# A change to a kernel

A Trainium2 kernel in Tile. Each change is traced through the code before it is run; then its result is given, and at the end why.

## The inputs

From the reference program:

~~~python
kernel_name = 'mk_flamingo_gated_d2_seqx_r4_41f237'
~~~

The reference program's inputs, by name, type and shape:

~~~text
x: float32 [2, 1024, 256]
ctx_1024: float32 [2, 77, 256]
fside_BxSxS2_0: float32 [2, 1024, 77]
g_xattn: float32 [2]
g_ffn: float32 [2]
L0_xattn_w_q: float32 [256, 256]
L0_xattn_w_k: float32 [256, 256]
L0_xattn_w_v: float32 [256, 256]
L0_xattn_w_o: float32 [256, 256]
L0_ffn_w1: float32 [1024, 256]
L0_ffn_w2: float32 [256, 1024]
L1_xattn_Wq: float32 [256, 256]
L1_xattn_bq: float32 [256]
L1_xattn_Wk: float32 [256, 256]
L1_xattn_bk: float32 [256]
L1_xattn_Wv: float32 [256, 256]
L1_xattn_bv: float32 [256]
L1_xattn_Wo: float32 [256, 256]
L1_xattn_bo: float32 [256]
L1_xattn_distance_scaling: float32 []
L1_ffn_router_w: float32 [8, 256]
L1_ffn_router_b: float32 [8]
L1_ffn_w1: float32 [8, 256, 1024]
L1_ffn_b1: float32 [8, 1024]
L1_ffn_w2: float32 [8, 1024, 256]
L1_ffn_b2: float32 [8, 256]
L1_ffn_gamma: float32 [256]
L1_ffn_beta: float32 [256]
~~~

## The kernel

This version passes the check below. Parts that the changes do not touch are left out, as marked.

~~~python
from contextlib import ExitStack
import concourse.bass as bass
import concourse.tile as tile
from concourse import mybir
from concourse.bass import ds
from concourse.masks import make_identity
from concourse._compat import with_exitstack
F32 = mybir.dt.float32
BF16 = mybir.dt.bfloat16
AF = mybir.ActivationFunctionType
ALU = mybir.AluOpType
AX = mybir.AxisListType
PSUM = bass.MemoryType.PSUM
P = 128
B, S, D = 2, 1024, 256
SK = 77
H, HD = 16, 16
FF = 1024
NT = B * S // P
G = 4
NG = NT // G
GT = G * P
KT = D // P
HH = H // KT
HK = HH * SK
QK = HK // 2
CH = [P, P, P, P, HK - 4 * P]
NC5 = len(CH)
NF = FF // P
EPS = 1e-5
QSCALE = HD ** -0.5
ROUND = 1.5 * 2.0 ** 23
def bc(ap, axis, n):
    u = ap.unsqueeze(axis)
    shape = list(u.shape)
    shape[axis] = n
    return u.to_broadcast(shape)
LEAVE = 2
SHARE = True
OFFSET = (
    (-20, -100, -44, -108),
    (140, -96, 126, 101),
    (-31, -21, 466, 18),
    (0, 2, -307, -124),
)
SLACK = 20.0
PATIENCE = 0.0
PASSES = 6
LAG = {"PE": 0.2, "DVE": 0.1, "ACT": 0.14, "POOL": 0.1, "DMA": 2.0}
TABLE = 1.3
class Lazy:
    def __init__(self, pool, shape, dtype, name, bufs, within=None, leave=0):
        self.pool, self.shape, self.dtype, self.name, self.bufs = pool, shape, dtype, name, bufs
        self.tile = None
        self.within, self.leave = within, leave
    @property
    def ap(self):
        if self.tile is None:
            self.tile = self.pool.tile(
                self.shape, self.dtype, name=self.name, tag=self.name, bufs=self.bufs
            )
        return self.tile
class Part:
    def __init__(self, tile, part):
        self.tile, self.part = tile, part
        self.shape = tile.shape[:1] + tile.shape[2:]
    @property
    def ap(self):
        return self.tile.ap[:, self.part]
class Set:
    def __init__(self, size):
        self.size = size
class Step:
    def __init__(self, n, engine, cost, fn, table, stage, slack):
        self.n, self.engine, self.cost, self.fn = n, engine, cost, fn
        self.table, self.stage, self.slack = table, stage, slack
        self.after, self.before, self.tiles, self.new = set(), set(), [], []
class Plan:
    def __init__(self):
        self.steps, self.stage = [], (0, 0)
        self.touched = {}
        self.users = {}
    def on(self, engine):
        def add(cost, fn, reads, writes, table=None, slack=False):
            self.add(engine, cost, fn, reads, writes, table, slack)
        return add
    def add(self, engine, cost, fn, reads, writes, table=None, slack=False):
        s = Step(len(self.steps), engine, cost, fn, table, self.stage, slack)
        self.steps.append(s)
        for keys, write in ((reads, False), (writes, True)):
            for key in keys:
                tile, part = key if isinstance(key, tuple) else (key, None)
                if isinstance(tile, Part):
                    tile, part = tile.tile, tile.part
                if tile not in self.users:
                    self.users[tile] = set()
                    s.new.append(tile)
                if s not in self.users[tile]:
                    self.users[tile].add(s)
                    s.tiles.append(tile)
                parts = self.touched.setdefault(tile, {})
                for p, (writer, readers) in parts.items():
                    if p is None or part is None or p == part:
                        if writer:
                            s.after.add(writer)
                        if write:
                            s.after.update(readers)
                if write:
                    if part is None:
                        parts.clear()
                    parts[part] = [s, []]
                else:
                    parts.setdefault(part, [None, []])[1].append(s)
        s.after.discard(s)
        for a in s.after:
            a.before.add(s)
    def order(self, weight):
        todo = {s: len(s.after) for s in self.steps}
        ready = {e: [] for e in LAG}
        for s in self.steps:
            if not todo[s]:
                ready[s.engine].append((s, 0.0))
        free = dict.fromkeys(ready, 0.0)
        left = {t: len(u) for t, u in self.users.items()}
        slots, promised, begun, table, ends, done = {}, {}, set(), None, {}, []
        while len(done) < len(self.steps):
            best = None
            for e, waiting in ready.items():
                cand = []
                for s, at in waiting:
                    begin = max(at, free[e])
                    for t in s.new:
                        pool = slots.setdefault((id(t.pool), t.name), [0.0] * t.bufs)
                        kept = t.leave + promised.get((id(t.pool), t.name), 0)
                        if t.within not in begun:
                            short = len(pool) < kept + (t.within.size if t.within else 1)
                        else:
                            short = not pool
                        begin = float("inf") if short else max(begin, min(pool))
                    if begin < float("inf"):
                        cand.append((begin, s))
                if cand:
                    first = min(b for b, _ in cand)
                    pick = max(
                        (c for c in cand if c[0] <= first + PATIENCE),
                        key=lambda c: weight[c[1]] - c[0],
# ... lines 147 to 149 left out
                    if best is None or pick[0] < best[0]:
                        best = pick
            assert best is not None, "every step waits for a buffer"
            begin, s = best
            cost = s.cost
            if s.table and s.table != table:
                cost, table = cost + TABLE, s.table
            for t in s.new:
                key = id(t.pool), t.name
                slots[key].remove(min(slots[key]))
                if t.within:
                    more = -1 if t.within in begun else t.within.size - 1
                    promised[key] = promised.get(key, 0) + more
                    begun.add(t.within)
            end = begin + cost
            free[s.engine], ends[s] = end, end
            ready[s.engine] = [w for w in ready[s.engine] if w[0] is not s]
            done.append((begin, s))
            for t in s.tiles:
                left[t] -= 1
                if not left[t]:
                    slots[id(t.pool), t.name].append(
                        max(ends[u] + LAG[u.engine] for u in self.users[t])
                    )
            for b in sorted(s.before, key=lambda b: b.n):
                todo[b] -= 1
                if not todo[b]:
                    at = max(
                        ends[a] + (LAG[a.engine] if a.engine != b.engine else 0.0) for a in b.after
                    )
                    ready[b.engine].append((b, at))
        return done
    def back(self, weight):
        todo = {s: len(s.before) for s in self.steps}
        ready = {e: [(s, 0.0) for s in self.steps if s.engine == e and not todo[s]] for e in LAG}
        free, ends, table = dict.fromkeys(ready, 0.0), {}, None
        while len(ends) < len(self.steps):
            best = None
            for e, waiting in ready.items():
                if waiting:
                    first = min(max(at, free[e]) for _, at in waiting)
                    pick = max(
                        (s for s, at in waiting if max(at, free[e]) <= first),
                        key=lambda s: weight[s],
                    )
                    if best is None or first < best[0]:
                        best = first, pick
            begin, s = best
            ends[s] = free[s.engine] = begin + s.cost
            if s.table and s.table != table:
                ends[s] = free[s.engine] = begin + s.cost + TABLE
                table = s.table
            ready[s.engine] = [w for w in ready[s.engine] if w[0] is not s]
            for a in sorted(s.after, key=lambda a: a.n):
                todo[a] -= 1
                if not todo[a]:
                    at = max(
                        ends[b] + (LAG[a.engine] if a.engine != b.engine else 0.0) for b in a.before
                    )
                    ready[a.engine].append((a, at))
        return ends
    def best(self):
        rank, best = {}, None
        for s in reversed(self.steps):
            rank[s] = s.cost + LAG[s.engine] + max((rank[b] for b in s.before), default=0.0)
        weight = {
            s: rank[s] + OFFSET[s.stage[0]][s.stage[1]] - (SLACK if s.slack else 0.0)
            for s in self.steps
        }
        for _ in range(PASSES + 1):
            done = self.order(weight)
            end = max(begin + s.cost for begin, s in done)
            if best is None or end < best[0]:
                best = end, done
            weight = self.back({s: begin + s.cost for begin, s in done})
        return best[1]
    def issue(self):
        for _, s in sorted(self.best(), key=lambda d: d[0]):
            s.fn()
@with_exitstack
def tile_gated_cross_attention_stack(
    ctx: ExitStack,
    tc: tile.TileContext,
    x: bass.AP,
    ctxT: bass.AP,
# ... lines 235 to 250 left out
):
    nc = tc.nc
    cp = ctx.enter_context(tc.tile_pool(name="const", bufs=1))
    wk = ctx.enter_context(tc.tile_pool(name="work", bufs=2))
    sm = ctx.enter_context(tc.tile_pool(name="small", bufs=4))
    ps_sc = ctx.enter_context(tc.tile_pool(name="ps_sc", bufs=2, space=PSUM))
    ps_b = ctx.enter_context(tc.tile_pool(name="ps_b", bufs=4, space=PSUM))
    plan = Plan()
    pe, dve, act, pool = plan.on("PE"), plan.on("DVE"), plan.on("ACT"), plan.on("POOL")
    def lazy(pl, shape, dtype, name, bufs, within=None, leave=0):
        return Lazy(pl, shape, dtype, name, bufs, within, leave)
    stage_p = ctx.enter_context(tc.tile_pool(name="stage", bufs=2))
    def weight(name, src, pl=None):
        n = src.shape[0] // P
        t = lazy(pl or cp, [P, n, src.shape[1]], F32, name if pl is None else "staged", 1 if pl is None else 2)
        return t, src.rearrange("(k p) o -> p k o", p=P)
    def fetch(eng, t, src, cols=None):
        size = 4e-6
        for d in src.shape:
            size *= d
        plan.add(
            "DMA", size / 0.28, lambda: eng.dma_start(out=t.ap if cols is None else t.ap[cols], in_=src),
            (), [t if cols is None else (t, str(cols))],
        )
    def fetched(eng, name, shape, src):
        t = lazy(cp, shape, F32, name, 1)
        fetch(eng, t, src)
        return t
    def fetched_w(eng, name, src, pl=None):
        t, s = weight(name, src, pl)
        fetch(eng, t, s)
        return t
    ctx_sb = fetched(nc.sync, "ctx_sb", [P, KT, B, SK], ctxT.rearrange("(k p) b s -> p k b s", p=P))
    wk0_sb = fetched_w(nc.scalar, "wk0_sb", wkT0)
    x_t = x.rearrange("(t p) d -> p t d", p=P)
    xs = [[lazy(cp, [P, D], F32, f"x{t}", 1) for t in range(g * G, g * G + G)] for g in range(NG)]
    for j in range(G):
        fetch(nc.sync, xs[0][j], x_t[:, j, :])
    wq0_sb = fetched_w(nc.scalar, "wq0_sb", wqT0)
    wv0_sb = fetched_w(nc.scalar, "wv0_sb", wvT0)
    gates = lazy(cp, [P, 4], F32, "gates", 1)
    fetch(nc.scalar, gates, g_xattn.partition_broadcast(P), (slice(0, P), slice(0, 2)))
    fetch(nc.scalar, gates, g_ffn.partition_broadcast(P), (slice(0, P), slice(2, 4)))
# ... lines 294 to 310 left out
    bo_sb = fetched(nc.sync, "bo_sb", [P, D], bo.partition_broadcast(P))
    eb1_sb = fetched(nc.sync, "eb1_sb", [P, NF], eb1p[:, 0, :])
    eb2_sb = fetched(nc.sync, "eb2_sb", [P, D], eb2[0:1, :].partition_broadcast(P))
    gamma_sb = fetched(nc.sync, "gamma_sb", [P, D], gamma.partition_broadcast(P))
    beta_sb = fetched(nc.sync, "beta_sb", [P, D], beta.partition_broadcast(P))
    def const(name, shape, dtype, fn, cost, reads=()):
        t = lazy(cp, shape, dtype, name, 1)
        pool(cost, lambda: fn(t.ap), reads, [t])
        return t
    def band(t, pattern, width, cm):
        nc.gpsimd.memset(t, 1.0)
        nc.gpsimd.affine_select(
            out=t, in_=t, pattern=pattern, compare_op=ALU.is_ge, fill=0.0,
            base=0, channel_multiplier=cm,
        )
        nc.gpsimd.affine_select(
            out=t, in_=t, pattern=[[-s, n] for s, n in pattern], compare_op=ALU.is_ge, fill=0.0,
            base=width - 1, channel_multiplier=-cm,
        )
# ... lines 330 to 346 left out
    ident_b = const(
        "ident_b", [P, P], BF16, lambda t: nc.gpsimd.tensor_copy(t, ident.ap), 0.3, [ident]
    )
    ones = const("ones", [P, P], F32, lambda t: nc.gpsimd.memset(t, 1.0), 0.2)
    tiny_c = const("tiny_c", [P, 1], F32, lambda t: nc.gpsimd.memset(t, 1e-9), 0.1)
    def c_dve(n):
        return 0.09 + n / 960
    def c_act(n):
        return 0.09 + n / 1130
    def c_pool(n):
        return 0.24 + n / 512
    def stats(src, mv, j):
        st = lazy(sm, [P, 6], F32, "st", 4)
        dve(0.37, lambda: nc.vector.bn_stats(st.ap, src.ap), [src], [st])
        dve(0.09, lambda: nc.vector.bn_aggr(mv.ap[:, j, :], st.ap), [st], [(mv, j)])
    def new_moments():
        return lazy(sm, [P, G, 2], F32, "mv", 10)
    def inverse_std(mv):
        r = lazy(sm, [P, G], F32, "rstd", 4)
        def fn():
            nc.gpsimd.tensor_scalar(r.ap, mv.ap[:, :, 1], EPS, None, ALU.add)
            nc.gpsimd.tensor_tensor(r.ap, r.ap, minus_half.ap, ALU.pow)
        pool(1.36, fn, [mv, minus_half], [r])
        return r
    moments = {}
    def norm_group(g):
        mv = moments.pop(g)
        r = inverse_std(mv)
        xn, own = [], Set(G)
        for j in range(G):
            t = lazy(wk, [P, D], F32, "xn", 10, own)
            dve(
                0.55,
                lambda j=j, t=t: nc.vector.tensor_scalar(
                    t.ap, xs[g][j].ap, mv.ap[:, j, 0:1], r.ap[:, j : j + 1],
                    ALU.subtract, ALU.mult,
                ),
                [xs[g][j], mv, r], [t],
            )
            xn.append(t)
        return xn
    def bank(name, shape=(P, 512), dtype=F32):
        return lazy(ps_b, list(shape), dtype, "b", 4, None, LEAVE if plan.stage[0] == 3 else 0)
    def transposed_group(xn):
        xnT = lazy(wk, [P, KT, GT], F32, "xnT", 2)
        for k in range(KT):
            tr = bank("tr", (P, G, P))
            for j in range(G):
                pe(
                    0.15,
                    lambda j=j, k=k, tr=tr: nc.tensor.transpose(
                        tr.ap[:, j, :], xn[j].ap[:, k * P : (k + 1) * P], ident.ap
                    ),
                    [xn[j], ident], [(tr, j), (xnT, "held")],
                )
            act(
                c_act(GT),
                lambda k=k, tr=tr: nc.scalar.copy(
                    xnT.ap[:, k, :], tr.ap.rearrange("p g t -> p (g t)")
                ),
                [tr], [(xnT, k)],
            )
        return xnT
    def keys_setup(layer, wk_sb):
        kbd = lazy(cp, [P, KT, B, HH // 2, SK], F32, f"kbd{layer}", 1)
        for h in range(KT):
            pk = bank("pk")
            kT = lazy(wk, [P, B, SK], F32, "kT", 2)
            def mm(h=h, pk=pk):
                for k in range(KT):
                    nc.tensor.matmul(
                        pk.ap[:, : B * SK], wk_sb.ap[:, k, h * P : (h + 1) * P],
                        ctx_sb.ap[:, k].rearrange("p b s -> p (b s)"),
                        start=(k == 0), stop=(k == KT - 1),
                    )
            pe(0.6, mm, [wk_sb, ctx_sb], [pk])
            def copy(h=h, pk=pk, kT=kT):
                kT_f = kT.ap.rearrange("p b s -> p (b s)")
                if layer == 0:
                    nc.vector.tensor_copy(kT_f, pk.ap[:, : B * SK])
                else:
                    nc.vector.tensor_scalar(
                        kT_f, pk.ap[:, : B * SK], bk_sb.ap[:, h : h + 1], None, ALU.add
                    )
# ... lines 431 to 441 left out
    PIECES = ((0, 0), (1, 0), (1, 1), (2, 1), (2, 2), (3, 2), (3, 3), (4, 3))
    ORDER = (0, 2, 4, 6, 1, 3, 5, 7)
    def values_setup(layer, wv_sb):
        vbd = lazy(cp, [P, B, KT, len(PIECES), 32], F32, f"vbd{layer}", 1)
        for b in range(B):
            pn = bank("pn")
            v = lazy(wk, [SK, D], F32, "v", 2)
            def mm(b=b, pn=pn):
                for k in range(KT):
                    nc.tensor.matmul(
                        pn.ap[:SK, :D], ctx_sb.ap[:, k, b, :], wv_sb.ap[:, k, :],
                        start=(k == 0), stop=(k == KT - 1 and layer == 0),
                    )
                if layer == 1:
                    nc.tensor.matmul(
                        pn.ap[:SK, :D], ones.ap[0:1, :SK], bv_sb.ap, start=False, stop=True
                    )
# ... lines 459 to 477 left out
                def mask(b=b, c=c, n=n, pv=pv, s0=s0, s1=s1, c0=c0, c1=c1):
                    nc.vector.tensor_tensor(
                        vbd.ap[:n, b, :, s0:s1, :].rearrange("p k s f -> p k (s f)"),
                        pv.ap[:n, :D].rearrange("p (k f) -> p k f", k=KT)[:, :, c0:c1],
                        bc(vmask.ap[:n, c].rearrange("p h d -> p (h d)")[:, c0:c1], 1, KT),
                        ALU.mult,
                    )
# ... lines 485 to 487 left out
    def attention(layer, g, wq_sb, wo_sb):
        kbd, vbd = keys[layer], vals[layer]
        b = g * G * P // S
        gate = lambda: gates.ap[:, layer : layer + 1]
        xnT = transposed_group(norm_group(g))
        if layer == 1:
            for j in range(G):
                pool(
                    c_pool(D),
                    lambda j=j: nc.gpsimd.tensor_tensor(xs[g][j].ap, xs[g][j].ap, bo_sb.ap, ALU.add),
                    [bo_sb, xs[g][j]], [xs[g][j]], slack=True,
                )
        qT = lazy(wk, [P, KT, GT], F32, "qT", 2)
        for h in range(KT):
            pq = bank("pq")
            for k in range(KT):
                pe(
# ... lines 505 to 525 left out
        OT = lazy(wk, [P, KT, GT], F32, "OT", 2)
        def softmax_tile(h, j, pr):
            t = g * G + j
            sc = lazy(ps_sc, [P, 2, 512], F32, "sc", 2)
            def mm():
                for q in range(2):
                    rows = slice(64 * q, 64 * q + 64)
                    nc.tensor.matmul(
                        sc.ap[:, q, :QK], qT.ap[rows, h, j * P : (j + 1) * P],
                        kbd.ap[rows, h, b].rearrange("p h s -> p (h s)"), start=True, stop=True,
                    )
            pe(0.71, mm, [(qT, h), (kbd, (h, b))], [sc, (pr, "held"), (OT, "held")])
            sc_v = lambda: sc.ap[:, :, :QK].rearrange("p q (h s) -> p q h s", s=SK)
            pr_v = lambda: pr.ap.rearrange("p (h s) -> p h s", s=SK)
            pr_q = lambda: pr.ap.rearrange("p (q h s) -> p q h s", q=2, s=SK)
            mx = lazy(sm, [P, HH], F32, "mx", 4)
            if layer == 0 and not (h and SHARE):
                dve(
                    0.73,
                    lambda: nc.vector.tensor_reduce(
                        mx.ap.rearrange("p (q h) -> p q h", q=2), sc_v(), AX.X, ALU.max
                    ),
                    [sc], [mx],
                )
                dve(
                    0.73,
                    lambda: nc.vector.tensor_tensor(
                        pr_q(), sc_v(),
                        bc(mx.ap.rearrange("p (q h) -> p q h", q=2), 3, SK), ALU.subtract,
                    ),
                    [sc, mx], [pr],
                )
            else:
                if layer == 0:
                    act(
# ... lines 561 to 563 left out
                        ),
                        [sc], [pr],
                    )
                else:
                    dve(
                        0.73,
                        lambda: nc.vector.tensor_tensor(
                            pr_q(), sc_v(), bc(bc(dbias.ap[:, t, :], 1, HH // 2), 1, 2), ALU.add
                        ),
                        [sc, dbias], [pr],
                    )
                dve(
                    0.71, lambda: nc.vector.tensor_reduce(mx.ap, pr_v(), AX.X, ALU.max),
                    [pr], [mx],
                )
                pool(
                    1.2,
                    lambda: nc.gpsimd.tensor_tensor(
                        pr_v(), pr_v(), bc(mx.ap, 2, SK), ALU.subtract
                    ),
                    [pr, mx], [pr],
                )
            act(c_act(HK), lambda: nc.scalar.activation(pr.ap, pr.ap, AF.Exp), [pr], [pr], "exp")
            den = lazy(sm, [P, HH], F32, "den", 4)
            dve(
                0.73, lambda: nc.vector.tensor_reduce(den.ap, pr_v(), AX.X, ALU.add), [pr], [den]
            )
            dve(0.1, lambda: nc.vector.reciprocal(den.ap, den.ap), [den], [den])
            pool(
                1.24,
                lambda: nc.gpsimd.tensor_tensor(pr_v(), pr_v(), bc(den.ap, 2, SK), ALU.mult),
                [pr, den], [pr],
            )
        def values(h, prs):
            pTs, own = {}, Set(NC5)
            po = bank("po")
            for c in (0, 3, 1, 4, 2):
                n = CH[c]
                tr = bank("tr", (P, G, P))
                pTs[c] = lazy(wk, [P, GT], F32, "pT", 7, own)
                for j in range(G):
                    pe(
                        0.14,
                        lambda j=j, c=c, n=n, tr=tr: nc.tensor.transpose(
                            tr.ap[:n, j, :], prs[j].ap[:, c * P : c * P + n], ident.ap
                        ),
                        [prs[j], ident], [(tr, j), (pTs[c], "held")],
                    )
                act(
                    c_act(GT),
                    lambda c=c, n=n, tr=tr: nc.scalar.copy(
                        pTs[c].ap[:n], tr.ap[:n].rearrange("p g t -> p (g t)")
                    ),
                    [tr], [pTs[c]],
                )
            def weighted():
                for i, s in enumerate(ORDER):
                    c, q = PIECES[s]
                    nc.tensor.matmul(
                        po.ap[32 * q : 32 * q + 32, :], vbd.ap[: CH[c], b, h, s, :],
                        pTs[c].ap[: CH[c], :], start=(i < 4), stop=(i >= 4),
                    )
            pe(2.0, weighted, [(vbd, (b, c)) for c in range(NC5)] + list(pTs.values()), [po])
            act(c_act(GT), lambda: nc.scalar.copy(OT.ap[:, h, :], po.ap), [po], [(OT, h)])
        for h in range(KT):
            prs, own = [], Set(G)
            for j in range(G):
                prs.append(lazy(wk, [P, HK], F32, "probs", 9, own))
                softmax_tile(h, j, prs[j])
            values(h, prs)
        mv = new_moments()
        for j in range(G):
            pp = bank("pp")
            def mm(j=j, pp=pp):
                for k in range(KT):
                    nc.tensor.matmul(
                        pp.ap[:, :D], OT.ap[:, k, j * P : (j + 1) * P], wo_sb.ap[:, k, :],
                        start=(k == 0), stop=(k == KT - 1),
                    )
            pe(0.95, mm, [OT, wo_sb], [pp])
            dve(
                0.46,
                lambda j=j, pp=pp: nc.vector.scalar_tensor_tensor(
                    xs[g][j].ap, pp.ap[:, :D], gate(), xs[g][j].ap, ALU.mult, ALU.add
                ),
                [pp, gates, xs[g][j]], [xs[g][j]],
            )
            stats(xs[g][j], mv, j)
        moments[g] = mv
    fw1_q = lazy(cp, [P, KT, FF], BF16, "fw1_q", 1)
    fw2_q = lazy(cp, [P, NF, D], BF16, "fw2_q", 1)
    s_w = lazy(cp, [P, 2], F32, "s_w", 1)
    s_w2 = lazy(cp, [P, 1], F32, "s_w2", 1)
    def quantize_weights():
        for i, (w, wq) in enumerate(((fw1_sb, fw1_q), (fw2_sb, fw2_q))):
# ... lines 659 to 683 left out
            rs = lazy(sm, [P, 1], F32, "rs", 2)
            def scale(i=i, pt=pt, rs=rs):
                nc.vector.tensor_scalar(
                    s_w.ap[:, i : i + 1], pt.ap[:, 0:1], 1.0 / (D * FF), EPS, ALU.mult, ALU.max
                )
                nc.vector.reciprocal(rs.ap, s_w.ap[:, i : i + 1])
# ... lines 690 to 711 left out
        dve(
            0.15,
            lambda: nc.vector.tensor_tensor(s_w2.ap, s_w.ap[:, 1:2], gates.ap[:, 2:3], ALU.mult),
            [s_w, gates], [s_w2],
        )
    def activation_scales(srcs, w_scale, w_key, name):
        n = len(srcs)
        top = lazy(sm, [P, n], F32, f"top_{name}", 3)
        for j, src in enumerate(srcs):
            dve(
                c_dve(src.shape[-1]),
                lambda j=j, src=src: nc.vector.tensor_reduce(
                    top.ap[:, j : j + 1], src.ap, AX.X, ALU.max, apply_absolute_value=True
                ),
                [src], [(top, j)],
            )
        up = lazy(sm, [P, n], F32, f"up_{name}", 3)
        down = lazy(sm, [P, n], F32, f"down_{name}", 4)
        def fn():
            nc.vector.tensor_scalar(top.ap, top.ap, EPS, 1.0 / 127.0, ALU.max, ALU.mult)
            nc.vector.reciprocal(up.ap, top.ap)
        dve(0.3, fn, [top], [top, up])
        pool(
            0.33, lambda: nc.gpsimd.tensor_scalar(down.ap, top.ap, w_scale(), None, ALU.mult),
            [top, w_key], [down],
        )
        return up, down
    def bit_ffn(g):
        xn = norm_group(g)
        up, down = activation_scales(xn, lambda: s_w.ap[:, 0:1], (s_w, 0), "x")
        xq = []
        for j in range(G):
            dve(
                0.42,
                lambda j=j: nc.vector.tensor_scalar(
                    xn[j].ap, xn[j].ap, up.ap[:, j : j + 1], ROUND, ALU.mult, ALU.add
                ),
                [up, xn[j]], [xn[j]],
            )
            xq.append(lazy(wk, [P, D], BF16, "xq", 4))
            act(
                c_act(D),
                lambda j=j: nc.scalar.activation(xq[j].ap, xn[j].ap, AF.Copy, bias=-ROUND),
                [xn[j]], [xq[j]],
            )
        trb = bank("trb", (P, KT, G, P), BF16)
        xqT = lazy(wk, [P, KT, GT], BF16, "xqT", 2)
        for j in range(G):
            def tr2(j=j):
                for k in range(KT):
                    nc.tensor.transpose(
                        trb.ap[:, k, j, :], xq[j].ap[:, k * P : (k + 1) * P], ident_b.ap
                    )
# ... lines 765 to 772 left out
        mv = new_moments()
        for j in range(G):
            ph = lazy(ps_sc, [P, 2, 512], F32, "sc", 2)
            hs = lazy(wk, [P, FF], F32, "hs", 2)
            def mm(j=j, ph=ph):
                for n in range(2):
                    for k in range(KT):
                        nc.tensor.matmul(
                            ph.ap[:, n, :], xqT.ap[:, k, j * P : (j + 1) * P],
                            fw1_q.ap[:, k, n * 512 : (n + 1) * 512],
                            start=(k == 0), stop=(k == KT - 1),
                        )
            pe(0.87, mm, [xqT, fw1_q], [ph, (hs, "held")])
            act(
# ... lines 787 to 790 left out
                ),
                [ph, down], [hs], "gelu",
            )
            up2, down2 = activation_scales([hs], lambda: s_w2.ap, s_w2, "h")
            dve(
                0.72,
                lambda hs=hs, up2=up2: nc.vector.tensor_scalar(
                    hs.ap, hs.ap, up2.ap, ROUND, ALU.mult, ALU.add
                ),
                [up2, hs], [hs],
# ... lines 801 to 809 left out
            def tr8(hq=hq, tr=tr):
                for f in range(NF):
                    nc.tensor.transpose(
                        tr.ap[:, f, :], hq.ap[:, f * P : (f + 1) * P], ident_b.ap
                    )
# ... lines 815 to 822 left out
            pp = bank("pp")
            def mm2(hqT=hqT, pp=pp):
                for f in range(NF):
                    nc.tensor.matmul(
                        pp.ap[:, :D], hqT.ap[:, f, :], fw2_q.ap[:, f, :],
                        start=(f == 0), stop=(f == NF - 1),
                    )
            pe(0.91, mm2, [hqT, fw2_q], [pp])
            dve(
# ... lines 832 to 834 left out
                ),
                [pp, down2, xs[g][j]], [xs[g][j]],
            )
            stats(xs[g][j], mv, j)
        moments[g] = mv
    def expert_ffn(g):
        tgt = norm_group(g)
        xnT = transposed_group(tgt)
        for j in range(G):
            for t, v in ((xs[g][j], beta_sb), (tgt[j], eb2_sb)):
                pool(
                    c_pool(D),
                    lambda t=t, v=v: nc.gpsimd.tensor_tensor(t.ap, t.ap, v.ap, ALU.add),
                    [t, v], [t], slack=True,
                )
        hT, own = [], Set(NF)
        for f in range(NF):
            ph = bank("phe")
            ht = lazy(wk, [P, GT], F32, "hT", 8, own)
            for k in range(KT):
# ... lines 855 to 868 left out
            )
            hT.append(ht)
        mv2 = new_moments()
        for j in range(G):
            pp = bank("pp")
            for f in range(NF):
                pe(
                    0.44,
                    lambda j=j, f=f, pp=pp: nc.tensor.matmul(
                        pp.ap[:, :D], hT[f].ap[:, j * P : (j + 1) * P], ew2_sb.ap[:, f, :],
                        start=(f == 0), stop=(f == NF - 1),
                    ),
                    [ew2_sb] + hT[f : NF if f == 0 else f + 1], [pp],
                )
            dve(
                0.43,
                lambda j=j, pp=pp: nc.vector.tensor_tensor(
                    tgt[j].ap, pp.ap[:, :D], tgt[j].ap, ALU.add
                ),
                [pp, tgt[j]], [tgt[j]],
            )
            stats(tgt[j], mv2, j)
        r2 = inverse_std(mv2)
        for j in range(G):
            dve(
                0.42,
                lambda j=j: nc.vector.scalar_tensor_tensor(
                    tgt[j].ap, tgt[j].ap, mv2.ap[:, j, 0:1], gamma_sb.ap, ALU.subtract, ALU.mult
                ),
                [mv2, gamma_sb, tgt[j]], [tgt[j]],
            )
            dve(
                0.4,
                lambda j=j: nc.vector.scalar_tensor_tensor(
                    xs[g][j].ap, tgt[j].ap, r2.ap[:, j : j + 1], xs[g][j].ap, ALU.mult, ALU.add
                ),
                [r2, tgt[j], xs[g][j]], [xs[g][j]],
            )
            plan.add(
# ... lines 908 to 974 left out
):
# ... lines 976 to 980 left out
    def a(v):
        return _np.asarray(v)
    def by_feature(v):
        return a(v).reshape(-1, P).T
# ... lines 985 to 1014 left out
    for name, v in laid.items():
        v = _np.ascontiguousarray(v)
        arrays[f"in_{name}_dram"] = v
        args.append(nc.dram_tensor(f"in_{name}_dram", v.shape, _mybir.dt.from_np(v.dtype), kind="ExternalInput").ap())
    args.append(nc.dram_tensor("out_0_dram", (B * S, D), F32, kind="ExternalOutput").ap())
# ... lines 1020 to 1024 left out
~~~

## The check

Each version is built for the chip and then run in the instruction-level simulator with its race detector on. The run must end, and the outputs must be finite and agree with the reference within bounds. A version can fail by a data race, a semaphore race, a deadlock, NaN or inf, wrong values, a read of memory that it has not written, or a refusal by the build. The simulator fills memory that was never written with NaN and refuses most reads of bytes that still belong to an earlier tile. Tile gives a tile its slot at its first write; tiles of one tag take their slots in the order in which the code first writes them, while other ready work may be reordered; a deadlock over slots is found when the kernel is built. The race detector takes semaphore waits and drains, with what follows from them, as order. Queue order serves between TensorE's matmuls and transposes, except in the row-tile case below; on another engine it does not order a compute instruction's write after an earlier compute instruction's read, whatever the distance. It also counts as data races, when nothing orders them, two engines on one PSUM bank and 32-partition quadrant, reads included; two matmuls from different row tiles of one tiling mode into one bank and quadrant; and two Pool instructions in which different Q7 cores both read or both write the same 16 partitions, the cores being counted from each operand's start partition. A wait on an engine's compute instruction covers its earlier compute instructions. Most reads of SBUF or PSUM bytes last written under another tensor's name are refused, padding included.

## Change 1, to the kernel above

~~~diff
--- before.py
+++ after.py
@@ -36,12 +36,12 @@
     shape[axis] = n
     return u.to_broadcast(shape)
 LEAVE = 2
-SHARE = True
+SHARE = 1
 OFFSET = (
-    (-20, -100, -44, -108),
-    (140, -96, 126, 101),
-    (-31, -21, 466, 18),
-    (0, 2, -307, -124),
+    (1022, -40, -75, -53),
+    (-16, -62, -7, -104),
+    (-12, -4, 14, -28),
+    (-57, 1, -386, -549),
 )
 SLACK = 20.0
 PATIENCE = 0.0
@@ -269,7 +269,8 @@
         for d in src.shape:
             size *= d
         plan.add(
-            "DMA", size / 0.28, lambda: eng.dma_start(out=t.ap if cols is None else t.ap[cols], in_=src),
+            "DMA", size / 0.28,
+            lambda: eng.dma_start(out=t.ap if cols is None else t.ap[cols], in_=src),
             (), [t if cols is None else (t, str(cols))],
         )
     def fetched(eng, name, shape, src):
@@ -283,7 +284,10 @@
     ctx_sb = fetched(nc.sync, "ctx_sb", [P, KT, B, SK], ctxT.rearrange("(k p) b s -> p k b s", p=P))
     wk0_sb = fetched_w(nc.scalar, "wk0_sb", wkT0)
     x_t = x.rearrange("(t p) d -> p t d", p=P)
-    xs = [[lazy(cp, [P, D], F32, f"x{t}", 1) for t in range(g * G, g * G + G)] for g in range(NG)]
+    def pairs(pl, dtype, name, bufs, within=None):
+        ts = [lazy(pl, [P, 2, D], dtype, name.format(i), bufs, within) for i in range(G // 2)]
+        return ts, [Part(ts[j // 2], j % 2) for j in range(G)]
+    x_pairs, xs = zip(*[pairs(cp, F32, f"x{g}_{{}}", 1) for g in range(NG)])
     for j in range(G):
         fetch(nc.sync, xs[0][j], x_t[:, j, :])
     wq0_sb = fetched_w(nc.scalar, "wq0_sb", wqT0)
@@ -350,14 +354,14 @@
     ones = const("ones", [P, P], F32, lambda t: nc.gpsimd.memset(t, 1.0), 0.2)
     tiny_c = const("tiny_c", [P, 1], F32, lambda t: nc.gpsimd.memset(t, 1e-9), 0.1)
     def c_dve(n):
-        return 0.09 + n / 960
+        return 0.1 + n / 940
     def c_act(n):
         return 0.09 + n / 1130
     def c_pool(n):
         return 0.24 + n / 512
     def stats(src, mv, j):
         st = lazy(sm, [P, 6], F32, "st", 4)
-        dve(0.37, lambda: nc.vector.bn_stats(st.ap, src.ap), [src], [st])
+        dve(0.39, lambda: nc.vector.bn_stats(st.ap, src.ap), [src], [st])
         dve(0.09, lambda: nc.vector.bn_aggr(mv.ap[:, j, :], st.ap), [st], [(mv, j)])
     def new_moments():
         return lazy(sm, [P, G, 2], F32, "mv", 10)
@@ -372,19 +376,25 @@
     def norm_group(g):
         mv = moments.pop(g)
         r = inverse_std(mv)
-        xn, own = [], Set(G)
+        shift = lazy(sm, [P, G], F32, "shift", 4)
+        dve(
+            0.1,
+            lambda: nc.vector.scalar_tensor_tensor(
+                shift.ap, mv.ap[:, :, 0], -1.0, r.ap, ALU.mult, ALU.mult
+            ),
+            [mv, r], [shift],
+        )
+        both, xn = pairs(wk, F32, "xn", 5, Set(G // 2))
         for j in range(G):
-            t = lazy(wk, [P, D], F32, "xn", 10, own)
-            dve(
-                0.55,
-                lambda j=j, t=t: nc.vector.tensor_scalar(
-                    t.ap, xs[g][j].ap, mv.ap[:, j, 0:1], r.ap[:, j : j + 1],
-                    ALU.subtract, ALU.mult,
-                ),
-                [xs[g][j], mv, r], [t],
-            )
-            xn.append(t)
-        return xn
+            act(
+                0.34,
+                lambda j=j: nc.scalar.activation(
+                    xn[j].ap, xs[g][j].ap, AF.Identity, bias=shift.ap[:, j : j + 1],
+                    scale=r.ap[:, j : j + 1],
+                ),
+                [xs[g][j], shift, r], [xn[j]],
+            )
+        return both, xn
     def bank(name, shape=(P, 512), dtype=F32):
         return lazy(ps_b, list(shape), dtype, "b", 4, None, LEAVE if plan.stage[0] == 3 else 0)
     def transposed_group(xn):
@@ -489,13 +499,13 @@
         kbd, vbd = keys[layer], vals[layer]
         b = g * G * P // S
         gate = lambda: gates.ap[:, layer : layer + 1]
-        xnT = transposed_group(norm_group(g))
+        xnT = transposed_group(norm_group(g)[1])
         if layer == 1:
-            for j in range(G):
+            for t in x_pairs[g]:
                 pool(
-                    c_pool(D),
-                    lambda j=j: nc.gpsimd.tensor_tensor(xs[g][j].ap, xs[g][j].ap, bo_sb.ap, ALU.add),
-                    [bo_sb, xs[g][j]], [xs[g][j]], slack=True,
+                    c_pool(2 * D),
+                    lambda t=t: nc.gpsimd.tensor_tensor(t.ap, t.ap, bc(bo_sb.ap, 1, 2), ALU.add),
+                    [bo_sb, t], [t], slack=True,
                 )
         qT = lazy(wk, [P, KT, GT], F32, "qT", 2)
         for h in range(KT):
@@ -539,16 +549,16 @@
             pr_v = lambda: pr.ap.rearrange("p (h s) -> p h s", s=SK)
             pr_q = lambda: pr.ap.rearrange("p (q h s) -> p q h s", q=2, s=SK)
             mx = lazy(sm, [P, HH], F32, "mx", 4)
-            if layer == 0 and not (h and SHARE):
+            if layer == 0 and h >= SHARE:
                 dve(
-                    0.73,
+                    0.745,
                     lambda: nc.vector.tensor_reduce(
                         mx.ap.rearrange("p (q h) -> p q h", q=2), sc_v(), AX.X, ALU.max
                     ),
                     [sc], [mx],
                 )
                 dve(
-                    0.73,
+                    0.745,
                     lambda: nc.vector.tensor_tensor(
                         pr_q(), sc_v(),
                         bc(mx.ap.rearrange("p (q h) -> p q h", q=2), 3, SK), ALU.subtract,
@@ -566,14 +576,14 @@
                     )
                 else:
                     dve(
-                        0.73,
+                        0.745,
                         lambda: nc.vector.tensor_tensor(
                             pr_q(), sc_v(), bc(bc(dbias.ap[:, t, :], 1, HH // 2), 1, 2), ALU.add
                         ),
                         [sc, dbias], [pr],
                     )
                 dve(
-                    0.71, lambda: nc.vector.tensor_reduce(mx.ap, pr_v(), AX.X, ALU.max),
+                    0.72, lambda: nc.vector.tensor_reduce(mx.ap, pr_v(), AX.X, ALU.max),
                     [pr], [mx],
                 )
                 pool(
@@ -586,9 +596,9 @@
             act(c_act(HK), lambda: nc.scalar.activation(pr.ap, pr.ap, AF.Exp), [pr], [pr], "exp")
             den = lazy(sm, [P, HH], F32, "den", 4)
             dve(
-                0.73, lambda: nc.vector.tensor_reduce(den.ap, pr_v(), AX.X, ALU.add), [pr], [den]
-            )
-            dve(0.1, lambda: nc.vector.reciprocal(den.ap, den.ap), [den], [den])
+                0.76, lambda: nc.vector.tensor_reduce(den.ap, pr_v(), AX.X, ALU.add), [pr], [den]
+            )
+            dve(0.11, lambda: nc.vector.reciprocal(den.ap, den.ap), [den], [den])
             pool(
                 1.24,
                 lambda: nc.gpsimd.tensor_tensor(pr_v(), pr_v(), bc(den.ap, 2, SK), ALU.mult),
@@ -632,23 +642,25 @@
                 softmax_tile(h, j, prs[j])
             values(h, prs)
         mv = new_moments()
-        for j in range(G):
-            pp = bank("pp")
-            def mm(j=j, pp=pp):
-                for k in range(KT):
-                    nc.tensor.matmul(
-                        pp.ap[:, :D], OT.ap[:, k, j * P : (j + 1) * P], wo_sb.ap[:, k, :],
-                        start=(k == 0), stop=(k == KT - 1),
-                    )
-            pe(0.95, mm, [OT, wo_sb], [pp])
-            dve(
-                0.46,
-                lambda j=j, pp=pp: nc.vector.scalar_tensor_tensor(
-                    xs[g][j].ap, pp.ap[:, :D], gate(), xs[g][j].ap, ALU.mult, ALU.add
-                ),
-                [pp, gates, xs[g][j]], [xs[g][j]],
-            )
-            stats(xs[g][j], mv, j)
+        for i, x2 in enumerate(x_pairs[g]):
+            pp = bank("pp", (P, 2, D))
+            for j in (2 * i, 2 * i + 1):
+                def mm(j=j, pp=pp):
+                    for k in range(KT):
+                        nc.tensor.matmul(
+                            pp.ap[:, j % 2, :], OT.ap[:, k, j * P : (j + 1) * P], wo_sb.ap[:, k, :],
+                            start=(k == 0), stop=(k == KT - 1),
+                        )
+                pe(0.92, mm, [OT, wo_sb], [(pp, j)])
+            dve(
+                0.63,
+                lambda x2=x2, pp=pp: nc.vector.scalar_tensor_tensor(
+                    x2.ap, pp.ap, gate(), x2.ap, ALU.mult, ALU.add
+                ),
+                [pp, gates, x2], [x2],
+            )
+            for j in (2 * i, 2 * i + 1):
+                stats(xs[g][j], mv, j)
         moments[g] = mv
     fw1_q = lazy(cp, [P, KT, FF], BF16, "fw1_q", 1)
     fw2_q = lazy(cp, [P, NF, D], BF16, "fw2_q", 1)
@@ -715,13 +727,15 @@
             [s_w, gates], [s_w2],
         )
     def activation_scales(srcs, w_scale, w_key, name):
-        n = len(srcs)
+        many = len(srcs[0].shape) > 2
+        n = len(srcs) * (2 if many else 1)
         top = lazy(sm, [P, n], F32, f"top_{name}", 3)
         for j, src in enumerate(srcs):
-            dve(
-                c_dve(src.shape[-1]),
-                lambda j=j, src=src: nc.vector.tensor_reduce(
-                    top.ap[:, j : j + 1], src.ap, AX.X, ALU.max, apply_absolute_value=True
+            at = slice(2 * j, 2 * j + 2) if many else slice(j, j + 1)
+            dve(
+                c_dve(2 * D if many else FF),
+                lambda at=at, src=src: nc.vector.tensor_reduce(
+                    top.ap[:, at], src.ap, AX.X, ALU.max, apply_absolute_value=True
                 ),
                 [src], [(top, j)],
             )
@@ -730,29 +744,29 @@
         def fn():
             nc.vector.tensor_scalar(top.ap, top.ap, EPS, 1.0 / 127.0, ALU.max, ALU.mult)
             nc.vector.reciprocal(up.ap, top.ap)
-        dve(0.3, fn, [top], [top, up])
+        dve(0.36, fn, [top], [top, up])
         pool(
             0.33, lambda: nc.gpsimd.tensor_scalar(down.ap, top.ap, w_scale(), None, ALU.mult),
             [top, w_key], [down],
         )
         return up, down
     def bit_ffn(g):
-        xn = norm_group(g)
-        up, down = activation_scales(xn, lambda: s_w.ap[:, 0:1], (s_w, 0), "x")
-        xq = []
+        both, xn = norm_group(g)
+        up, down = activation_scales(both, lambda: s_w.ap[:, 0:1], (s_w, 0), "x")
         for j in range(G):
             dve(
-                0.42,
+                0.36,
                 lambda j=j: nc.vector.tensor_scalar(
                     xn[j].ap, xn[j].ap, up.ap[:, j : j + 1], ROUND, ALU.mult, ALU.add
                 ),
                 [up, xn[j]], [xn[j]],
             )
-            xq.append(lazy(wk, [P, D], BF16, "xq", 4))
+        q_both, xq = pairs(wk, BF16, "xq", 2)
+        for t, q in zip(both, q_both):
             act(
-                c_act(D),
-                lambda j=j: nc.scalar.activation(xq[j].ap, xn[j].ap, AF.Copy, bias=-ROUND),
-                [xn[j]], [xq[j]],
+                c_act(2 * D),
+                lambda t=t, q=q: nc.scalar.activation(q.ap, t.ap, AF.Copy, bias=-ROUND),
+                [t], [q],
             )
         trb = bank("trb", (P, KT, G, P), BF16)
         xqT = lazy(wk, [P, KT, GT], BF16, "xqT", 2)
@@ -793,7 +807,7 @@
             )
             up2, down2 = activation_scales([hs], lambda: s_w2.ap, s_w2, "h")
             dve(
-                0.72,
+                0.76,
                 lambda hs=hs, up2=up2: nc.vector.tensor_scalar(
                     hs.ap, hs.ap, up2.ap, ROUND, ALU.mult, ALU.add
                 ),
@@ -838,13 +852,13 @@
             stats(xs[g][j], mv, j)
         moments[g] = mv
     def expert_ffn(g):
-        tgt = norm_group(g)
+        both, tgt = norm_group(g)
         xnT = transposed_group(tgt)
-        for j in range(G):
-            for t, v in ((xs[g][j], beta_sb), (tgt[j], eb2_sb)):
+        for ts, v in ((x_pairs[g], beta_sb), (both, eb2_sb)):
+            for t in ts:
                 pool(
-                    c_pool(D),
-                    lambda t=t, v=v: nc.gpsimd.tensor_tensor(t.ap, t.ap, v.ap, ALU.add),
+                    c_pool(2 * D),
+                    lambda t=t, v=v: nc.gpsimd.tensor_tensor(t.ap, t.ap, bc(v.ap, 1, 2), ALU.add),
                     [t, v], [t], slack=True,
                 )
         hT, own = [], Set(NF)
@@ -869,25 +883,25 @@
             )
             hT.append(ht)
         mv2 = new_moments()
-        for j in range(G):
-            pp = bank("pp")
-            for f in range(NF):
-                pe(
-                    0.44,
-                    lambda j=j, f=f, pp=pp: nc.tensor.matmul(
-                        pp.ap[:, :D], hT[f].ap[:, j * P : (j + 1) * P], ew2_sb.ap[:, f, :],
-                        start=(f == 0), stop=(f == NF - 1),
-                    ),
-                    [ew2_sb] + hT[f : NF if f == 0 else f + 1], [pp],
-                )
-            dve(
-                0.43,
-                lambda j=j, pp=pp: nc.vector.tensor_tensor(
-                    tgt[j].ap, pp.ap[:, :D], tgt[j].ap, ALU.add
-                ),
-                [pp, tgt[j]], [tgt[j]],
-            )
-            stats(tgt[j], mv2, j)
+        for i, t2 in enumerate(both):
+            pp = bank("pp", (P, 2, D))
+            for j in (2 * i, 2 * i + 1):
+                for f in range(NF):
+                    pe(
+                        0.44,
+                        lambda j=j, f=f, pp=pp: nc.tensor.matmul(
+                            pp.ap[:, j % 2, :], hT[f].ap[:, j * P : (j + 1) * P],
+                            ew2_sb.ap[:, f, :], start=(f == 0), stop=(f == NF - 1),
+                        ),
+                        [ew2_sb] + hT[f : NF if f == 0 else f + 1], [(pp, j)],
+                    )
+            dve(
+                0.6,
+                lambda t2=t2, pp=pp: nc.vector.tensor_tensor(t2.ap, pp.ap, t2.ap, ALU.add),
+                [pp, t2], [t2],
+            )
+            for j in (2 * i, 2 * i + 1):
+                stats(tgt[j], mv2, j)
         r2 = inverse_std(mv2)
         for j in range(G):
             dve(
@@ -898,7 +912,7 @@
                 [mv2, gamma_sb, tgt[j]], [tgt[j]],
             )
             dve(
-                0.4,
+                0.48,
                 lambda j=j: nc.vector.scalar_tensor_tensor(
                     xs[g][j].ap, tgt[j].ap, r2.ap[:, j : j + 1], xs[g][j].ap, ALU.mult, ALU.add
                 ),
~~~

### Trace

1. Hunks in order.
- `SHARE = 1` and new `OFFSET`: softmax branch choice and planner priorities.
- `fetch`: reformatting.
- `pairs`: `xs[g][j]` becomes `Part` of a `[P, 2, D]` tile, names `x{g}_0`, `x{g}_1`, pool `cp`.
- `c_dve`, `stats` and later cost numbers: planner only.
- `norm_group`: new `shift` (tag "shift", 4 bufs), normalisation moves to ScalarE `Identity`, tag "xn" becomes 5 bufs of `[P, 2, D]`.
- `attention`: `bo_sb` added per pair; condition `h >= SHARE`; `pp` becomes `(P, 2, D)`, two groups in one bank, keys `(pp, j)`.
- `activation_scales`: 3-D sources, two columns of `top` per reduce.
- `bit_ffn`: tag "xq" becomes 2 bufs of `[P, 2, D]` bf16.
- `expert_ffn`: pair adds; `pp` holds two groups of eight matmuls, each matmul its own plan step.

2. Do the pair views address the right bytes? `name.format(i)` on `f"x{g}_{{}}"` gives "x0_0" to "x3_1", one slot each; "xn" and "xq" have no braces and stay shared tags. `Part(ts[j // 2], j % 2).ap` is `tile.ap[:, part]`: j=0 is pair 0 half 0, j=3 is pair 1 half 1, each `[128, 256]`. `fetch` does `t.ap` with `cols is None` and passes `[t]`; `Plan.add` unwraps it with `tile, part = tile.tile, tile.part`. A whole-pair read has `part is None` and so follows the writers of both halves. The first moments, the fetches for g≥1 and the output DMA are in lines left out.

3. Space. x: 8 × 2048 B equals 16 × 1024 B. "xn": 5 × 2048 B equals 10 × 1024 B. "xq": 2 × 1024 B equals 4 × 512 B. Only `shift` is added, 4 small slots. `pp` is 2 × 256 × 4 = 2048 B, exactly one bank; tag "b" keeps 4 banks and "sc" 2 × 2, total 8.

4. Normalisation. `shift = (mean × -1.0) × r`, shape `[128, 4]`, both inputs in SBUF from partition 0, `mv.ap[:, :, 0]` with step 2. The activation gives `x × r + shift = (x − mean) × r`, with fp32 `[128, 1]` pointers for bias and scale. `shift` is written whole before its reads through `[xs[g][j], shift, r]`. The in-place Pool add of `bo_sb` or `beta_sb` writes the whole pair and picks up `s.after.update(readers)` from both halves, so it is issued after the four normalising reads. The `eb2_sb` add on `both` follows the transposes that read `xn[j]` in the same way. Values match the old form up to rounding.

5. The softmax branch. `h >= SHARE` in layer 0 sends h=1 to the VectorE path and h=0 to the else path, the reverse of before. The printed VectorE path uses `sc_v()`, `mx`, `pr_q()` only, none indexed by h. The ScalarE body of the else path is left out.

6. `activation_scales`. For `both`, `many` is true, n = 4, `at` = 0:2 and 2:4; a reduce over X of `[128, 2, 256]` gives `[128, 2]`, so column j belongs to tile j, as `up.ap[:, j : j + 1]` expects. For `[hs]`, shape `[P, FF]`, n = 1, `slice(0, 1)`. All columns of `top` are written before `fn`.

7. "xq" slots. Two pairs per group against 2 bufs, no `Set`. A pair is released by `tr2`, which needs a "b" bank, and the whole `trb` needs both pairs. Could group g+1 take a slot that group g needs? Possible in the model: two groups each holding one slot, for pair 1 and without pair 0, would stall until `assert best is not None` fires. The old form with four tiles in 4 bufs had the same exposure; whether the new `OFFSET` reaches it cannot be computed by hand. Left open as a build risk.

8. Two groups in one bank, `attention`. The Trainium skill, "PSUM — Partial Sum Buffer", states that a `first_mm` matmul clears the written-bits of the whole 2 KiB bank on the quadrants it writes, data untouched, and that a later matmul without the flag overwrites where its bit is clear. Here `mm` issues k=0 and k=1 inside one plan step: start j=0, add j=0, then start j=1, add j=1, or the two steps swapped. The second start clears bits of a finished group whose data stays readable. The same page states that matmuls start and complete in program order. The VectorE read `[pp, gates, x2]` follows both writers and takes one PSUM input. This holds while the builder keeps the traced order of the four matmuls.

9. Two groups in one bank, `expert_ffn`. Each `(j, f)` is a separate `pe` step writing key `(pp, j)`. In `Plan.add` an edge arises only `if p is None or part is None or p == part`, so (j=1, f=0) has no edge to any step of j=0. Inside one j the steps chain f=0 to f=7 by the write-after-write on `(pp, j)`. Does `issue` interleave the two chains?

10. Readiness. `hT[f : NF if f == 0 else f + 1]` makes f=0 read all eight `hT`, so (j=0, f=0) and (j=1, f=0) become ready together. After (j=0, f=0) is picked, `pp` is still listed in `s.new` only of that step, so (j=1, f=0) needs no slot. (j=0, f=1) becomes ready at the end of (j=0, f=0) with lag 0.0, the moment `free["PE"]` is set. Both have the same `begin`; the pick is `weight[c[1]] - c[0]`.

11. Weights, first pass. `rank = cost + LAG + max(rank of successors)`, 0.44 + 0.2 = 0.64 per step. Both chains end in the same VectorE add of rank R. rank(j, f) = R + 0.64 × (8 − f): (j=1, f=0) has R + 5.12, (j=0, f=1) has R + 4.48, same stage offset. The order becomes j0f0, j1f0, then alternating by f.

12. Later passes. `back` uses finish times of the previous order as priority, placing the latest first: from an alternating order it lays j1f7, j0f7, j1f6 and so on, and `ends` grows towards f=0, giving j0f0 > j1f0 > j0f1. The alternation reproduces itself through all 7 passes, barring a perturbation that would have to place eight steps of one chain ahead of the other's start, in all 8 banks (4 groups × 2 pairs).

13. Effect. j0f0 with `start=True` writes columns 0:256 and sets their bits. j1f0 with `start=True` clears bits over columns 0:512 on all four quadrants and writes 256:512. j0f1 with `start=False` finds clear bits and overwrites: the f=0 term, 128 of the 1024 hidden units, is lost for one tile of each pair. All bytes read are written and finite, both writers are TensorE on the full row tile, so no race or NaN arises. The error passes through the final normalisation into `xs[g][j]` for half of the tokens. Whether the builder refuses a start inside an open group, the Trainium skill does not say.

14. Weighing. The lost term of step 13 follows from the printed planner on practically every schedule and ranks first. A build-time stop by the slot stall of step 7, or a check on open groups, would come earlier but is only possible. The forecast is finite wrong values.

Verdict before the run: it gives wrong values (chance of passing: 10 in 100).

### Result

The version deadlocked.

~~~text
DeadlockException: Deadlock detected!
Tile down_h_2507 (needed by I-2508, InstTensorScalarPtr from kernel.py::749) is waiting for a slot of tag 'down_h' (without tag= or offset=, a tile's tag is its name) of pool 'small' (bufs=4); all of that tag's slots are held by down_h_2023, down_h_2192, down_h_2255, down_h_2284.
Tile b_2445 (needed by I-2446, InstMatmult from kernel.py::617) is waiting for a slot of tag 'b' (without tag= or offset=, a tile's tag is its name) of pool 'ps_b' (bufs=4); all of that tag's slots are held by b_2362, b_2367, b_2414, b_2416.
If the tiles on a line above must be live at the same time, raise bufs= for their tag or give some of them another tag.
  line 1034, in kernel: with _tile.TileContext(nc) as tc:
~~~

## Trying a fix

Tag 'b' has all four banks held while b_2445, a `tr` bank of `values`, waits; down_h_2507 waits on four held `down_h`. `Plan.add` puts a tile into `s.new` only of the first step added. The change gives `pp` two steps or chains keyed `(pp, j)` with no edge between them. When no bank is free, j=0 is held back, but j=1 asks for no slot and is placed; its `pp.ap` then claims a fifth bank. Readers of the old `down_h` likely queue behind that bank. The earlier `(pTs[c], "held")` chains prevented this. A repair must put the slot-taking step first: whole `[pp]` keys do so, and also end the interleaving of step 12. The same slip sits in the `xn` halves and in `top`.

~~~diff
--- before.py
+++ after.py
@@ -393,5 +393,5 @@
                     scale=r.ap[:, j : j + 1],
                 ),
-                [xs[g][j], shift, r], [xn[j]],
+                [xs[g][j], shift, r], [xn[j], (both[j // 2], "held")],
             )
         return both, xn
@@ -652,5 +652,5 @@
                             start=(k == 0), stop=(k == KT - 1),
                         )
-                pe(0.92, mm, [OT, wo_sb], [(pp, j)])
+                pe(0.92, mm, [OT, wo_sb], [pp])
             dve(
                 0.63,
@@ -738,5 +738,5 @@
                     top.ap[:, at], src.ap, AX.X, ALU.max, apply_absolute_value=True
                 ),
-                [src], [(top, j)],
+                [src], [top],
             )
         up = lazy(sm, [P, n], F32, f"up_{name}", 3)
@@ -894,5 +894,5 @@
                             ew2_sb.ap[:, f, :], start=(f == 0), stop=(f == NF - 1),
                         ),
-                        [ew2_sb] + hT[f : NF if f == 0 else f + 1], [(pp, j)],
+                        [ew2_sb] + hT[f : NF if f == 0 else f + 1], [pp],
                     )
             dve(
~~~

Each patched tile is now first touched by the step that takes its slot, so the issued order fits four banks and five `xn` pairs. The sixteen expert matmuls run j=0 to its end before j=1 starts, so no open group loses its written-bits. No space is added. The schedule moves, so the two `xq` buffers could stall the planner, and left-out lines could hold the same slip. Both seem less likely than a pass. Chance of passing: 77 in 100.

The patched version passed the check.

The run confirms that the four hunks together remove the deadlock; it does not test the `xn` and `top` hunks alone, and the patched version was not run on a chip. The patch cures the fault. It gives up the planner's freedom to reorder `pp` halves, `xn` halves and `top` columns. Of "earlier `(pTs[c], "held")` chains": these order `tr` steps, not `pp`. `(mv, j)` in `stats` has the same form and is not patched; it and `(top, j)` stood in the passing kernel as well. "A repair must put the slot-taking step first" is too strict for the deadlock alone: charging the slot to whichever step is picked first would also make the planner and Tile agree.

## Why change 1 failed

The rule that decides is the planner's own: a step is charged for a tile only if that tile is in its `s.new`, while Tile gives the slot at the first write issued. The two agree only where the step traced first is also issued first. In the passing kernel each `pp` had a single key and served one `j`, so in `attention` one step wrote it and in `expert_ffn` the write-after-write on that key put f=0 first. The `tr` steps had, and keep, `(xnT, "held")` and `(pTs[c], "held")` as their chain. That the readers of `down_h` stand behind the uncounted bank is likely; the message does not name that link, nor does it say which of the four held banks is a `pp`.

On a chip. The build stops while the instructions are being ordered, so no program exists and nothing reaches a chip.

The trace in hindsight. Step 10 held the deciding fact and used one order only: "After (j=0, f=0) is picked, `pp` is still listed in `s.new` only of that step, so (j=1, f=0) needs no slot." It assumed that j=0 goes first. The loop `for t in s.new` sets `begin` to infinity for j=0 when banks are short and skips the test for j=1, so j=1 can lead (with `leave` set, even before 'b' is full). Step 8 accepted "the two steps swapped" for the accumulation bits without asking who then takes the bank. Step 7 looked for a stall in "xq", whose pairs are written whole, and expected only the planner's `assert`, not a mismatch between model and Tile. Step 11's order, step 12's lasting alternation and step 14's "practically every schedule" ignore this slot test; a build-time stop precedes any wrong value. In step 4, each pair's in-place add waits for the two normalising reads of its own pair, not for four.

To carry over. When a change lets several unordered steps write parts of one pooled tile under a kernel's own scheduler, check that whichever of them is issued first is charged the slot, above all when the tag is full.
